# A change to a kernel

A Trainium2 kernel in raw Bass. Each change is traced through the code before it is run; then its result is given, and at the end why.

## The inputs

The reference program's inputs, by name, type and shape:

~~~text
L0_attn_x: float32 [4, 1024, 128]
L0_attn_qkv_w: float32 [128, 384]
L0_attn_qkv_b: float32 [384]
L0_attn_out_w: float32 [128, 128]
L0_attn_out_b: float32 [128]
L0_ffn_router_w: float32 [8, 128]
L0_ffn_rg: float32 [8, 128, 512]
L0_ffn_ru: float32 [8, 128, 512]
L0_ffn_rd: float32 [8, 512, 128]
L0_ffn_sg: float32 [128, 1024]
L0_ffn_su: float32 [128, 1024]
L0_ffn_sd: float32 [1024, 128]
L1_attn_ln_gamma: float32 [128]
L1_attn_ln_beta: float32 [128]
L1_attn_Wq: float32 [128, 128]
L1_attn_bq: float32 [128]
L1_attn_Wk: float32 [128, 128]
L1_attn_bk: float32 [128]
L1_attn_Wv: float32 [128, 128]
L1_attn_bv: float32 [128]
L1_attn_Wo: float32 [128, 128]
L1_attn_bo: float32 [128]
L1_attn_mu: float32 [1, 1, 1, 1]
L1_ffn_wqkv: float32 [2, 128, 1536]
L1_ffn_q_scale: float32 [2, 64]
L1_ffn_k_scale: float32 [2, 64]
L1_ffn_wo: float32 [2, 512, 128]
L1_ffn_ln_g: float32 [2, 128]
L1_ffn_ln_b: float32 [2, 128]
L1_ffn_w1: float32 [2, 128, 682]
L1_ffn_b1: float32 [2, 682]
L1_ffn_w2: float32 [2, 341, 128]
L1_ffn_b2: float32 [2, 128]
L2_attn_g: float32 [1]
L2_attn_uv_w: float32 [640, 128]
L2_attn_gamma: float32 [2, 128]
L2_attn_beta: float32 [2, 128]
L2_attn_w_rel: float32 [255]
L2_attn_o_w: float32 [128, 256]
L2_attn_res_scale: float32 [128]
L2_ffn_router_w: float32 [8, 128]
L2_ffn_wg: float32 [8, 128, 512]
L2_ffn_wu: float32 [8, 128, 512]
L2_ffn_wd: float32 [8, 512, 128]
L3_attn_Wq: float32 [128, 128]
L3_attn_Wk: float32 [128, 128]
L3_attn_Wv: float32 [128, 128]
L3_attn_Wb: float32 [16, 128]
L3_attn_Wo: float32 [128, 128]
L3_attn_conv_q: float32 [128, 4]
L3_attn_conv_k: float32 [128, 4]
L3_attn_conv_v: float32 [128, 4]
L3_attn_o_norm_w: float32 [8]
L3_ffn_W1: float32 [128, 512]
L3_ffn_b1: float32 [512]
L3_ffn_quantum_phases: float32 [512]
L3_ffn_quantum_weights_real: float32 [512]
L3_ffn_quantum_weights_imag: float32 [512]
L3_ffn_W2: float32 [512, 128]
L3_ffn_b2: float32 [128]
~~~

## The kernel

This version passes the check below. Parts that the changes do not touch are left out, as marked.

~~~python
from contextlib import ExitStack
import numpy as np
import concourse.bass as bass
from concourse import mybir
F32 = mybir.dt.float32
BF16 = mybir.dt.bfloat16
I32 = mybir.dt.int32
ALU = mybir.AluOpType
ACT = mybir.ActivationFunctionType
AX = mybir.AxisListType.X
NT = 4096
NC = 32
NB = 4
T = 1024
CAP = 640
SLOTS = 8 * CAP
S8 = 8.0 ** -0.5
LAST = "last"
class Signal:
    def __init__(self, sem):
        self.sem, self.n, self.at = sem, 0, {}
    def up(self, key=None, by=1):
        self.n += by
        self.at[key] = self.n
        return self.sem, by
class Rehearsal:
    def then_inc(self, sem, by):
        return self
# ... lines 29 to 35 stand in the diff
        self.op, self.met, self.real = op, met, real
    def wait_ge(self, signal, key=LAST):
        if key is LAST:
            count = signal.n
        else:
            count = signal.at[key] if self.real else signal.at.get(key, 0)
        if self.met.get(signal, 0) < count:
            self.met[signal] = count
            if self.real:
                self.op.wait_ge(signal.sem, count)
class Banks:
    def __init__(self):
        self.of, self.until = {}, {}
    def take(self, e, bank, key, *until):
        for signal, event in self.until.get(bank, ()):
            e.wait_ge(signal, event)
# ... lines 52 to 69 left out
    def sb(self, shape, dt=F32, c=None):
        self.n += 1
        return (c or self.ctx).enter_context(self.nc.sbuf_tensor(f"t{self.n}", shape, dt))
# ... lines 73 to 108 left out
def program(nc, a, out):
    ctx = ExitStack()
    with ctx:
        core = Core(nc, ctx)
        sb, dram, stage, sig = core.sb, core.dram, core.stage, core.sig
        PS = ctx.enter_context(nc.psum_tensor("PS", [128, 8, 512], F32))
        PM, PV, SC = sig("pe_products"), sig("pe_weighted"), sig("pe_scores")
        AC, PW = sig("act_done"), sig("act_weights")
        DV, DG = sig("dve_done"), sig("dve_gated")
        PO = sig("pool_done")
# ... lines 119 to 138 left out
        def norm_dve(e, src, dst, eps, tag, counted=False):
            if not counted:
                for c in range(NC):
                    e.op.bn_stats(stats[:, c, :], src[:, c, :]).then_inc(*DV.up())
                e.wait_ge(DV)
            for c in range(NC):
                e.op.bn_aggr(mv[:, c, :], stats[:, c, :]).then_inc(*DV.up())
# ... lines 146 to 148 left out
            e.op.reciprocal(rs[:], rs[:]).then_inc(*DV.up())
# ... lines 150 to 153 left out
            for c in range(0, NC, 2):
                e.op.tensor_scalar(dst[:, c, :], src[:, c, :], rs[:, c:c + 1], nm[:, c:c + 1], ALU.mult,
                                   ALU.add).then_inc(*DV.up((tag, c)))
        def norm_act(e, src, dst, tag):
# ... lines 158 to 160 left out
            for c in range(1, NC, 2):
                e.op.activation(dst[:, c, :], src[:, c, :], ACT.Identity, bias=nm[:, c:c + 1],
                                scale=rs[:, c:c + 1]).then_inc(*AC.up((tag, c)))
        def turn_pe(e, src, tag, ring, wait, evac, n=NC):
            for j in range(n // 4):
                wait(j)
                b = take(e, ring.next(), (tag, "turn", j), *[(s, (tag, "turned", j)) for s in evac(j)])
                for k in range(4):
                    t = e.op.transpose(PS[:, b, k * 128:(k + 1) * 128], src[:, 4 * j + k, :], ident[:])
# ... lines 170 to 180 left out
        def turn_dve_scaled(e, dst, tag, scale, bias, n=NC):
            for j in range(n // 4):
                e.wait_ge(PM, (tag, "turn", j))
                e.op.tensor_scalar(dst[:, 512 * j:512 * j + 512], PS[:, bank((tag, "turn", j)), :], scale, bias,
# ... lines 185 to 189 left out
        def norm_stage(src, dst, eps, tag, turned=None, load=None, scale=None, bias=None, counted=False,
# ... lines 191 to 193 left out
            def pe(e):
# ... lines 195 to 199 left out
                turn_pe(e, dst, tag, Ring(*range(8)), wait, only_dve if scale is not None else alternate)
            def act(e):
                norm_act(e, src, dst, tag)
                if turned is not None and scale is None:
                    turn_act(e, turned, tag)
            def dve(e):
                if load:
                    e.wait_ge(LD, "x")
                norm_dve(e, src, dst, eps, tag, counted)
                if turned is None:
                    return
                if scale is None:
                    turn_dve(e, turned, tag)
                else:
                    turn_dve_scaled(e, turned, tag, scale, bias)
            stage(pe=pe if turned is not None else None, act=act, dve=dve, sp=sp if load else also_sp,
                  pool=pool)
        def attention(first, wq, wk, wv, bq, bk, bvb, wo, extra, load, row, mix=None, also=None):
            with ExitStack() as c:
                KP = 48
# ... lines 220 to 222 left out
                NU = 2 * NB
                TILES = ((0, 3), (3, 3), (6, 2))
                Qx = [sb([128, 4, T], BF16, c) for _ in range(2)]
                Kx = [sb([128, 4, T], BF16, c) for _ in range(2)]
                Vx = [sb([128, 8, 16, 9], F32, c) for _ in range(2)]
                part = [[sb([128, 512], BF16, c) for _ in range(3)] for _ in range(2)]
                QF = sb([128, 512], F32, c)
                R1 = sb([128, 512], F32, c)
                P = [sb([128, 4 if first else 8, 512], F32, c) for _ in range(4)]
                OS = sb([128, 512], F32, c)
                ATT = sb([128, 8, 128], F32, c)
                ATT_T = [sb([128, 512], F32, c) for _ in range(2)]
                rc = sb([128, 2, 2, 4], F32, c)
                if first:
                    MX = [sb([128, 2, 8], F32, c) for _ in range(2)]
                    M = sb([128, 2, 8], F32, c)
                    MP = sb([128, 2, 2, 8], F32, c)
# ... lines 240 to 245 stand in the diff
                    RB = sb([128, NR, 2, 128], F32, c)
                qD = dram([2, NB, 3, 128, T], BF16)
                ONES = sig("ones_in")
                SENT = [sig("parts_out0"), sig("parts_out1")]
                HEADS = [sig("heads_in0"), sig("heads_in1")]
                MOUT = sig("max_out")
                MIN = [sig("max_in0"), sig("max_in1")]
                HEAD0 = [sig("first_pair_in0"), sig("first_pair_in1")]
                first_parts = (part, [[P[3][:, y, 256 * x:256 * x + 256].bitcast(BF16) for y in range(3)]
                                      for x in range(2)])
                consts = [P[3][0:3, y, 0:256].bitcast(BF16) for y in ((3,) if first else (4, 5, 6, 7))]
                QS = ((QF, P[0][:, 0, :]), (P[0][:, 2, :], P[1][:, 0, :]))
                RS = ((R1, P[0][:, 1, :]), (P[0][:, 3, :], P[1][:, 1, :]))
                W = (wq, wk)
                BB = (bq, bk)
                NX = len(wq)
                PVB, MISC = 6, 7
                def order():
# ... lines 264 to 266 left out
                        if i:
                            yield "split", 0, (i - 1) // 2, (i - 1) % 2
                    yield "split", 0, 1, 1
                    for kq in range(2):
                        yield "v", 0, kq
                    yield "fetch", 0
                    if row is not None:
                        yield "bias",
                    if first:
                        for p in range(2):
                            for qc in range(8):
                                yield "max", p, qc
                            yield "parts", p
                            yield "send", p
                    for p in range(NP):
                        for k in range(8):
# ... lines 283 to 288 stand in the diff
                                if k or p:
                                    yield ("pv", p, k - 1) if k else ("pv", p - 1, 7)
                                if k == 0 and 2 <= p + 1 < NP:
                                    yield "parts", p + 1
                                if k == 1 and 2 <= p + 1 < NP:
                                    yield "send", p + 1
                            else:
                                for ti in range(3):
                                    yield "tile", p, k // 4, k % 4, ti
                                    if ti == 0 and (k > 5 or k < 2 and p):
                                        yield "pv", p if k > 1 else p - 1, 2 * ((k + 2) % 8) + 1
                                    if ti == 2 and (k > 4 or k == 0 and p):
                                        yield "pv", p if k else p - 1, 2 * ((k + 3) % 8)
                                if k == 1 and p:
                                    yield "evac", p - 1
                            if k == 3 and p:
# ... lines 305 to 317 left out
                def spread(p, k):
                    b, i = p // 8, p % 8
                    if i == 0 and b and k >= 4:
                        yield ("turn", "proj")[k % 2], b - 1, (k - 4) // 2
                    if b + 1 < NB and i in (1, 2, 3) and k in (2, 5, 7):
                        f = 3 * (i - 1) + (2, 5, 7).index(k)
                        if f < 4 * NX:
                            q = f // NX
                            yield "qk", b + 1, q // 2, q % 2, f % NX
                            if f % NX == NX - 1:
                                yield "split", b + 1, q // 2, q % 2
                    if b + 1 < NB and i == 5 and k in (5, 7):
                        yield "v", b + 1, (k - 5) // 2
                def taken(p, k):
                    if k < 0:
                        p, k = p - 1, 7
                    return p and k == 3 or any(True for _ in spread(p, k))
# ... lines 335 to 340 stand in the diff
                    if p:
                        e.wait_ge(HEADS[p // 4 % 2], p // 4)
                    else:
                        for side in range(2):
                            e.wait_ge(HEAD0[side], 0)
                RANKS = ((0, 0, 0, 1, 1, 2), (0, 1, 2, 0, 1, 0))
                def first_rows(e, side, qi, hf):
                    e.wait_ge(PO, ("split", 0, qi, hf))
                    for j, p3 in enumerate(RANKS[qi]):
                        lo, ns = 64 * side + 8 * j, slice(512 * hf, 512 * hf + 512)
                        e.op.dma_start((Qx, Kx)[qi][0][lo:lo + 8, 0, ns],
                                       first_parts[qi][hf][p3][64 * side:64 * side + 8, :]).then_inc(*HEAD0[side].up(0, 16))
                def const_rows(e):
                    e.wait_ge(DV, "ones")
                    for u in range(2):
                        for lo in (KP, 64 + KP):
                            for x, (dst, src, n) in enumerate(
                                    ((Kx, consts[0], 2),) if first else
                                    ((Kx, consts[0], 1), (Kx, consts[1], 1), (Kx, consts[2], 1), (Qx, consts[3], 3))):
                                at = lo + x % 3
                                e.op.dma_start(dst[u][at:at + n, :, :].rearrange("p h (a n) -> p (h a) n", a=2),
                                               src[0:n, :].unsqueeze(1).broadcast_to([n, 8, 512])).then_inc(
                                    *ONES.up("ones", 16))
                def mate(p):
                    return p + 2 if p + 2 < NP else None
                def loaded(e):
                    if load:
                        e.wait_ge(LD, "w")
                    else:
                        e.wait_ge(LD)
                def pe(e):
                    n = 0
                    ring = Ring(4, 5, MISC) if first else Ring(MISC)
                    early = Ring(0, 1, 2, 3)
                    ends = Ring(4, 5) if first else Ring(0, 3)
                    loaded(e)
                    def maxima(p, qc, side, hf):
                        j, lo = p % 4, 64 * side
# ... lines 379 to 387 stand in the diff
                        j, lo = p % 4, 64 * side
                        return e.op.matmul(PS[:, bk, :], Kx[p // 4 % 2][lo:lo + rows, j, kb * 128:kb * 128 + 128],
                                           Qx[p // 4 % 2][lo:lo + rows, j, hf * 512:hf * 512 + 512], start=True,
                                           stop=True)
                    for what, *i in order():
                        if what == "qk":
                            b, qi, hf, x = i
                            bm = early.next() if b == 0 else ring.next()
                            take(e, bm, (what, *i), (DV, (what, *i)))
                            e.op.matmul(PS[:, bm, :], W[qi][x], XT[:, b * T + hf * 512:b * T + hf * 512 + 512],
                                        start=True, stop=True).then_inc(*PM.up((what, *i)))
                        elif what == "v":
                            b, kq = i
                            bm = take(e, ring.next(), (what, *i), (DV, (what, *i)))
                            for k in range(4):
                                x0 = b * T + (4 * kq + k) * 128
# ... lines 404 to 406 left out
                        elif what == "max":
                            p, qc = i
                            for hf in range(2):
                                for side in range(2):
                                    maxima(p, qc, side, hf)
# ... lines 412 to 417 left out
                        elif what == "step":
# ... lines 419 to 422 left out
                            for side in range(2):
                                for hf in range(2):
                                    bs = take(e, ring.next(), (what, p, k, side, hf), (PW, (p, k, side, hf)))
                                    score(bs, p, k, side, hf).then_inc(*SC.up((p, k, side, hf)))
                                    if mate(p) is not None:
                                        maxima(mate(p), k, 1 - side, hf)
# ... lines 429 to 447 left out
                        elif what == "pv":
# ... lines 449 to 457 left out
                            for side in range(2):
                                for hf in range(2):
                                    gq = 32 * (2 * side + hf)
                                    x = 2 * hf + side
                                    src = P[(8 * p + kb) % 4][:, x, :] if first else P[kb // 2][:, 4 * (kb % 2) + x, :]
                                    t = e.op.matmul(PS[gq:gq + 9, PVB, :], Vx[p // 8 % 2][:, kb, 8 * side + p % 8, :],
                                                    src, start=kb == 0, stop=kb == 7)
# ... lines 465 to 488 left out
                def act(e):
# ... lines 490 to 495 left out
                    for what, *i in order():
# ... lines 497 to 500 left out
                        elif what == "split" and i[0] == 0:
                            b, qi, hf = i
                            e.wait_ge(DV, ("less", qi, hf))
                            e.op.copy(first_parts[qi][hf][1][:], QS[qi][hf][:]).then_inc(*AC.up(("middle", qi, hf)))
                            if qi or hf:
                                first_rows(e, 1, (2 * qi + hf - 1) // 2, 1 - hf)
                            if qi and hf:
                                first_rows(e, 1, 1, 1)
                        elif what == "step":
                            p, k = i
                            x = 8 * p + k
                            if x > 3:
                                e.wait_ge(PV, ((x - 4) // 8, (x - 4) % 8))
                            elif x == 3:
                                third_free(e)
                            for side in range(2):
                                for hf in range(2):
# ... lines 518 to 523 stand in the diff
                            bk = 3 * (n % 2)
                            n += 1
                            e.wait_ge(SC, (what, *i))
                            if ps:
                                x = 12 * p + 3 * blk + ti
                                dst = SGM[x % 3][:, 0:nu, :]
                                if x > 2:
                                    e.wait_ge(DG, ((x - 3) // 12, (x - 3) // 3 % 4, (x - 3) % 3))
                            else:
                                dst = P[blk][:, u0:u0 + nu, :]
                                if p:
                                    e.wait_ge(PV, (p - 1, 2 * blk + 1))
                                elif blk == 3 and ti == 0:
                                    third_free(e)
                            if gated(p, ps):
                                t = e.op.activation(dst, PS[:, bk:bk + nu, :], ACT.Sigmoid, scale=S8)
                            else:
                                t = e.op.activation(dst, PS[:, bk:bk + nu, :], ACT.Exp, scale=S8)
# ... lines 542 to 548 left out
                def dve(e):
                    def then():
                        e.wait_ge(DV)
                        return e.op
                    e.op.memset(PS[:, PVB, :], 0.0).then_inc(*DV.up("zeroed"))
                    e.op.memset(consts[-1][0:2 if first else 3, :], 1.0).then_inc(*DV.up("ones"))
                    def minus_mu():
                        nmu, mu, parts = extra
                        e.op.tensor_scalar(nmu, mu, -1.0 / S8, None, ALU.mult).then_inc(*DV.up())
                        for x in range(3):
                            then().tensor_copy(parts[:, x:x + 1], nmu).then_inc(*DV.up())
                            if x < 2:
                                then().tensor_tensor(nmu, nmu, parts[:, x:x + 1], ALU.subtract).then_inc(*DV.up())
                        e.wait_ge(DV)
                        for x in range(3):
                            e.op.tensor_copy(consts[x][0:1, :], parts[0:1, x:x + 1].broadcast_to([1, 512])).then_inc(
                                *DV.up("ones"))
                    loaded(e)
                    def maxima(p, qc, side):
# ... lines 568 to 573 stand in the diff
                    for what, *i in order():
                        if what == "qk":
                            b, qi, hf, x = i
                            bb = BB[qi][x]
                            e.wait_ge(PM, (what, *i))
                            if b == 0:
                                src = PS[:, bank((what, *i)), :]
                                if first:
                                    e.op.scalar_tensor_tensor(
                                        out=(QS, RS)[x][qi][hf][:], in0=src, scalar=bb,
                                        in1=extra[x][:, hf * 512:hf * 512 + 512], op0=ALU.add,
                                        op1=ALU.mult).then_inc(*DV.up((what, *i)))
                                    if x:
                                        then().tensor_tensor(QS[qi][hf][:], QS[qi][hf][:], RS[qi][hf][:], ALU.add).then_inc(
                                            *DV.up(("sum", qi, hf)))
                                else:
                                    e.op.tensor_scalar(QS[qi][hf][:], src, bb, None, ALU.add).then_inc(
# ... lines 591 to 603 left out
                        elif what == "split" and i[0] == 0:
                            b, qi, hf = i
                            e.wait_ge(AC, ("high", qi, hf))
                            e.op.tensor_tensor(QS[qi][hf][:], QS[qi][hf][:], first_parts[qi][hf][0][:],
                                               ALU.subtract).then_inc(*DV.up(("less", qi, hf)))
# ... lines 609 to 624 left out
                        elif what == "max":
                            p, qc = i
                            for side in range(2):
                                maxima(p, qc, side)
                        elif what == "step":
                            p, k = i
                            if mate(p) is not None:
                                for side in range(2):
                                    maxima(mate(p), k, 1 - side)
                        elif what == "parts":
                            p, = i
                            then().tensor_scalar(M[:], MX[p % 2][:], -1.0, None, ALU.mult).then_inc(
# ... lines 637 to 662 left out
                        elif what == "divide":
# ... lines 664 to 666 left out
                            then().reciprocal(rc[:], view[:, :, :, :, 8]).then_inc(*DV.up())
# ... lines 668 to 683 left out
                        elif what == "proj":
# ... lines 685 to 687 left out
                            if row is not None:
# ... lines 689 to 695 left out
                def pool(e):
                    def then():
                        e.wait_ge(PO)
                        return e.op
                    for x in Vx:
                        e.op.memset(x[:], 0.0).then_inc(*PO.up())
                    e.wait_ge(PO)
                    for x in Vx:
                        e.op.memset(x[:, :, :, 8:9], 1.0).then_inc(*PO.up("vz"))
                    if mix:
                        e.wait_ge(GYS[0])
                        e.wait_ge(GYS[1])
                    for what, *i in order():
                        if what == "bias":
                            loaded(e)
                            if also:
                                e.wait_ge(DV, "also")
                            e.op.tensor_tensor(X[:], X[:], bc3(row[:]), ALU.add).then_inc(*PO.up("bias"))
                        elif what == "row":
                            ch, = i
                            if ch < NC:
# ... lines 717 to 722 stand in the diff
                            if b == 0:
                                e.wait_ge(AC, ("middle", qi, hf))
                                pt = first_parts[qi][hf]
                                e.op.tensor_tensor(pt[2][:], QS[qi][hf][:], pt[1][:], ALU.subtract).then_inc(
                                    *PO.up(("split", b, qi, hf)))
                                continue
                            e.wait_ge(DV, ("qk", b, qi, hf, NX - 1))
                            if first:
                                then().tensor_tensor(QF[:], QF[:], R1[:], ALU.add).then_inc(*PO.up())
                            if b == 1:
                                for side in range(2):
                                    e.wait_ge(HEAD0[side], 0)
                            if qi:
                                e.wait_ge(SENT[hf], (b, 0, hf))
                            else:
                                e.wait_ge(SENT[hf], (b - 1, 1, hf))
# ... lines 739 to 743 left out
                def sp(e):
# ... lines 745 to 751 left out
                    for what, *i in order():
# ... lines 753 to 766 left out
                        elif what == "fetch":
# ... lines 768 to 774 left out
                            for qi, rank in enumerate(RANKS):
                                dst = (Qx, Kx)[qi][u % 2]
                                for side in range(2):
                                    h0, h1 = 64 * side + 32 * (u % 2) + 8 * own, 64 * side + 32 * (u % 2) + 32
                                    for j, p3 in enumerate(rank):
                                        lo = 64 * side + 8 * j
                                        e.op.dma_start(dst[lo:lo + 8, own:4, :],
                                                       qD[qi, b, p3, h0:h1, :].rearrange("(h d) t -> d h t", d=8)
                                                       ).then_inc(*HEADS[u % 2].up(u, 16))
                            if u == 0 and first:
                                const_rows(e)
                        elif what == "send":
# ... lines 787 to 793 left out
                            for side in range(2):
                                lo = 64 * side + KP
                                e.op.dma_start(Qx[p // 4 % 2][lo:lo + 2, p % 4, :], mD[p, side]).then_inc(
# ... lines 797 to 804 left out
        NR = 8
        GR = [sig(f"row_in{i}") for i in range(NR)]
        SENT = sig("rows_sent")
        def row_stats(e, ch):
            e.wait_ge(DV)
            e.op.bn_stats(stats[:, ch, :], X[:, ch, :]).then_inc(*DV.up())
        class Mixture:
# ... lines 812 to 821 left out
            def consts(self, e):
                for t, src in ((self.rw, a[self.router]), (self.pri, a["prio"]), (self.tri, a["tri"]),
                               (self.ones, a["ones"]), (self.tok, a["tok"])):
                    e.op.dma_start(t[:], src).then_inc(*RT.up("route", 16))
# ... lines 826 to 833 left out
            def bits_pool(self, e):
                for r, bit in enumerate(range(28, -1, -2)):
                    for k in range(3):
                        e.op.memset(self.bits[:, r, k:k + 1], (k + 1) << bit).then_inc(*PO.up("bits"))
            def weights(self, e, x):
                w, i = self.ws[x % self.slots], x % self.slots
                for t, name in zip(w, self.names):
                    src = a[self.pre + name][x]
                    if t is w[2]:
                        src = src.rearrange("(k p) h -> p k h", p=128)
                    e.op.dma_start(t[:], src).then_inc(*self.WE[i].up(x, 16))
# ... lines 845 to 858 left out
            def route_pe(self, e):
# ... lines 860 to 870 left out
                def flip(key, *tiles):
                    e.wait_ge(DV, key)
                    for i, x in enumerate(tiles):
# ... lines 874 to 897 left out
            def route_act(self, e):
# ... lines 899 to 901 left out
                e.wait_ge(DV, "less")
                e.op.activation(self.E1[:], self.LG[:], ACT.Exp).then_inc(*AC.up("exp"))
            def route_dve(self, e):
# ... lines 905 to 909 left out
                def then():
                    e.wait_ge(DV)
                    return e.op
# ... lines 913 to 928 left out
                if not self.second:
                    e.wait_ge(AC, "mean_root")
                    then().reciprocal(m[:], m[:]).then_inc(*DV.up())
                    then().tensor_tensor(LG[:], LG[:], bc(m), ALU.mult).then_inc(*DV.up())
                then().tensor_reduce(p1[:], LG[:], AX, ALU.max).then_inc(*DV.up())
                then().tensor_tensor(LG[:], LG[:], bc(p1), ALU.subtract).then_inc(*DV.up("less"))
# ... lines 935 to 937 left out
                then().reciprocal(m[:], m[:]).then_inc(*DV.up())
# ... lines 939 to 957 left out
                then().reciprocal(m[:], m[:]).then_inc(*DV.up())
# ... lines 959 to 981 left out
                else:
# ... lines 983 to 986 left out
                    for r, bit in enumerate(range(28, -1, -2)):
# ... lines 988 to 991 left out
                        for k in range(3):
                            e.op.tensor_scalar(GE[k], WT, zf[:, k:k + 1], None, ALU.is_ge, ALU.add,
                                               accum_out=cnt[:, 0, k:k + 1]).then_inc(*DV.up(("count", bit)))
# ... lines 995 to 1028 left out
                for k, K in enumerate((K1, K2)):
                    yield
                    dst, src, w = self.picks[k]
# ... lines 1032 to 1039 left out
                    then().tensor_copy(src[:], m[:]).then_inc(*DV.up())
                    then().tensor_tensor(m[:], m[:], p1[:], ALU.add).then_inc(*DV.up())
                    then().tensor_copy(dst[:], m[:]).then_inc(*DV.up("picks"))
            def send(self, e):
                e.wait_ge(GZ, "zeros")
                for ch in range(NC):
                    for dst, src, w in self.picks:
# ... lines 1047 to 1049 left out
            def gather(self, e, RB, ch, S=DV):
                if ch >= NR:
                    e.wait_ge(S, ("row", ch - NR))
                for k, (dst, src, w) in enumerate(self.picks):
                    e.op.indirect_dma_start(
                        RB[:, ch % NR, k, :], None, GY,
                        bass.IndirectOffsetOnAxis(ap=src[:, ch:ch + 1], axis=0)).then_inc(*GR[ch % NR].up(ch, 16))
            def combine_pool(self, e, RB, ch):
                y = RB[:, ch % NR]
                e.wait_ge(GR[ch % NR], ch)
                for k, (dst, src, w) in enumerate(self.picks):
# ... lines 1061 to 1064 left out
            def combine(self, e, RB, ch):
                e.wait_ge(GR[ch % NR], ch)
                for k, (dst, src, w) in enumerate(self.picks):
                    e.wait_ge(DV)
                    e.op.scalar_tensor_tensor(out=X[:, ch, :], in0=RB[:, ch % NR, k, :], scalar=w[:, ch:ch + 1],
# ... lines 1070 to 1176 left out
        def shared_expert(mix, sg, su, sd, load):
            nf = 8
            with ExitStack() as c:
# ... lines 1180 to 1193 left out
                def pe(e):
# ... lines 1195 to 1198 left out
                    for what, j, f in order():
# ... lines 1200 to 1210 left out
                        elif what == "down":
                            b = take(e, ring2.next(), ("d", j), (DV, ("x", j)))
                            for k in range(4):
                                for f in range(nf):
                                    e.wait_ge(DV, (j, f))
                                    t = e.op.matmul(PS[:, b, k * 128:(k + 1) * 128],
                                                    H[j % 2][:, f, k * 128:(k + 1) * 128], sd[:, f, :], start=f == 0,
# ... lines 1218 to 1249 left out
        def norm_twice(gb, load):
            with ExitStack() as c:
# ... lines 1252 to 1258 left out
                def act(e):
# ... lines 1260 to 1264 left out
                    for ch in range(1, NC, 2):
                        e.op.activation(XA[:, ch, :], X[:, ch, :], ACT.Identity, bias=n2[:, ch:ch + 1],
                                        scale=r2[:, ch:ch + 1]).then_inc(*AC.up(("xa", ch)))
                def dve(e):
                    def then():
                        e.wait_ge(DV)
                        return e.op
                    for ch in range(NC):
                        e.op.bn_aggr(mv[:, ch, :], stats[:, ch, :]).then_inc(*DV.up())
                    then().tensor_scalar(rs[:], mv[:, :, 1], 1e-5, None, ALU.add).then_inc(*DV.up("var"))
                    e.wait_ge(AC, "root")
                    e.op.reciprocal(rs[:], rs[:]).then_inc(*DV.up())
# ... lines 1277 to 1282 left out
                    then().reciprocal(r2[:], r2[:]).then_inc(*DV.up())
# ... lines 1284 to 1292 left out
        class LocalLoads:
# ... lines 1294 to 1298 left out
            def load(self, e):
                e.op.dma_start(self.wqkv[:], a["L1_ffn_wqkv"][0]).then_inc(*self.W1.up("w", 16))
                e.op.dma_start(self.xp[:], a["xpos"]).then_inc(*self.XB.up("w", 16))
                for l in range(2):
                    for i, nme in enumerate(("q", "k")):
# ... lines 1304 to 1306 left out
        def local_layers(ahead):
# ... lines 1308 to 1312 left out
            with ExitStack() as c0:
# ... lines 1314 to 1348 left out
                def load_ffn(e, l):
# ... lines 1350 to 1352 left out
                    for k, n in enumerate(sizes):
# ... lines 1354 to 1361 left out
                def local_attention(l):
# ... lines 1363 to 1365 left out
                    with ExitStack() as c:
# ... lines 1367 to 1513 left out
                        def act(e):
# ... lines 1515 to 1521 left out
                            for what, n in rounds(("proj", 1), ("v", 1), ("root", 2), ("pT", 5), ("scores", 4), ("qkT", 3),
# ... lines 1523 to 1548 left out
                                elif what == "scores":
# ... lines 1550 to 1552 left out
                                    for h in (0, 2, 4, 6, 1, 3, 5, 7):
                                        e.op.activation(PB[i][:, h, :], PS[:, SB + h % 2, 128 * (h // 2):128 * (h // 2) + 128],
                                                        ACT.Exp, bias=mx[i][:, h:h + 1],
                                                        accum_out=su[i][:, h:h + 1]).then_inc(*AC.up(("exp", n, h)))
# ... lines 1557 to 1568 left out
                        def dve(e):
                            def then():
                                e.wait_ge(DV)
                                return e.op
# ... lines 1573 to 1586 left out
                            for what, n in rounds(("cos", 1), ("scores", 4), ("lengths", 3), ("pT", 5), ("y", 6), ("add", 1),
# ... lines 1588 to 1608 left out
                                elif what == "lengths":
                                    if n % 2 == 0:
# ... lines 1611 to 1613 left out
                                        then().reciprocal(r[:], r[:]).then_inc(*DV.up(("lengths", n // 2)))
# ... lines 1615 to 1621 left out
                                elif what == "scores":
# ... lines 1623 to 1625 left out
                                    e.op.tensor_reduce(
                                        mx[i][:].rearrange("p (a b) -> p b a", b=2),
                                        PS[:, SB:SB + 2, :].rearrange("p b (a n) -> p b a n", a=4), AX, ALU.max,
                                        negate=True).then_inc(*DV.up(("max", n)))
                                elif what == "share":
                                    e.wait_ge(AC, ("exp", n, 7))
                                    e.op.reciprocal(su[i][:], su[i][:]).then_inc(*DV.up(("share", n)))
# ... lines 1633 to 1638 left out
                                elif what == "stats":
                                    if n > 31 - 5 and n < 30:
                                        b = n - 27
                                        e.wait_ge(SHIFT[b], "rows")
                                        for ch in range(8 * b, 8 * b + 8):
                                            e.op.bn_stats(stats[:, ch, :], HK[:, ch, :]).then_inc(*DV.up())
                                        e.wait_ge(DV)
                                        for ch in range(8 * b, 8 * b + 8):
                                            e.op.bn_aggr(mv[:, ch, :], stats[:, ch, :]).then_inc(*DV.up())
# ... lines 1648 to 1682 left out
                def local_ffn(l):
                    with ExitStack() as c:
# ... lines 1685 to 1707 left out
                        def pe(e):
                            ring, ring2 = Ring(*range(6)), Ring(6, 7)
                            e.wait_ge(W3)
                            for what, j, k in order():
# ... lines 1712 to 1730 left out
                                elif what == "down":
                                    b = take(e, ring2.next(), ("d", j), (DV, ("y", j)))
                                    for q in range(4):
                                        for k, n in enumerate(sizes):
# ... lines 1735 to 1739 left out
                        def act(e):
# ... lines 1741 to 1744 left out
                            for what, j, k in order():
                                if what == "norm":
                                    for ch in (4 * j + 1, 4 * j + 3):
                                        e.op.activation(HK[:, ch, :], HK[:, ch, :], ACT.Identity, bias=nm[:, ch:ch + 1],
                                                        scale=rs[:, ch:ch + 1]).then_inc(*AC.up(("norm", j)))
                                elif what == "turn":
                                    if j % 2:
                                        e.wait_ge(PM, ("turn", j))
                                        e.op.activation(HT[:, 512 * j:512 * j + 512], PS[:, bank(("turn", j)), :],
                                                        ACT.Identity, bias=gl[:, 1:2], scale=gl[:, 0:1]).then_inc(
# ... lines 1755 to 1762 left out
                        def dve(e):
                            e.wait_ge(SHIFT[3])
                            for ch in range(24, NC):
                                e.op.bn_stats(stats[:, ch, :], HK[:, ch, :]).then_inc(*DV.up())
                            e.wait_ge(DV)
                            for ch in range(24, NC):
                                e.op.bn_aggr(mv[:, ch, :], stats[:, ch, :]).then_inc(*DV.up())
# ... lines 1770 to 1772 left out
                            e.op.reciprocal(rs[:], rs[:]).then_inc(*DV.up())
# ... lines 1774 to 1825 left out
        def layer_two():
            sc = 128.0 ** -0.5
            with ExitStack() as c:
# ... lines 1829 to 1841 left out
                with ExitStack() as c1:
                    XS = sb([128, NC, 128], c=c1)
                    sv, cc = sb([128, NC], c=c1), sb([128, NC], c=c1)
                    def sp(e):
# ... lines 1846 to 1848 left out
                        for t, src in ((w, a["L2w"]), (gam, a["L2g"]), (rope, a["rope2"].rearrange("k p t -> p k t")),
# ... lines 1850 to 1852 left out
                            e.op.dma_start(t[:], src).then_inc(*GC.up("w", 16))
# ... lines 1854 to 1862 left out
                    def act(e):
# ... lines 1864 to 1867 left out
                        for ch in range(1, NC, 2):
                            e.op.activation(XN[:, ch, :], X[:, ch, :], ACT.Identity, bias=nm[:, ch:ch + 1],
                                            scale=rs[:, ch:ch + 1]).then_inc(*AC.up(("xn", ch)))
                        turn_act(e, XT, "xn")
                        e.wait_ge(DV, "cc")
                        for ch in range(1, NC, 2):
                            e.wait_ge(AC, ("xn", ch))
                            e.op.activation(XS[:, ch, :], XN[:, ch, :], ACT.Copy, scale=cc[:, ch:ch + 1]).then_inc(
                                *AC.up(("xs", ch)))
                        turn_act(e, XST, "xs")
                    def dve(e):
                        def then():
                            e.wait_ge(DV)
                            return e.op
                        for ch in range(NC):
                            e.op.bn_aggr(mv[:, ch, :], stats[:, ch, :]).then_inc(*DV.up())
                        then().tensor_scalar(rs[:], mv[:, :, 1], 1e-5, None, ALU.add).then_inc(*DV.up("var"))
                        e.wait_ge(AC, "root")
                        e.op.reciprocal(rs[:], rs[:]).then_inc(*DV.up())
# ... lines 1887 to 1895 left out
                        then().reciprocal(cc[:], cc[:]).then_inc(*DV.up())
# ... lines 1897 to 1905 left out
                def unit(bs):
                    route = bs[0] == 0
                    last = bs[-1]
                    with ExitStack() as c1:
# ... lines 1910 to 1918 left out
                        else:
                            RB = sb([128, NR, 2, 128], c=c1)
# ... lines 1921 to 1983 left out
                        def pe(e):
# ... lines 1985 to 1989 left out
                            for what, b, jb in order():
# ... lines 1991 to 1993 left out
                                elif what in ("base", "u"):
                                    for x, q in enumerate((0, 128) if what == "u" else (512, 640)):
# ... lines 1996 to 2035 left out
                        def act(e):
                            for what, b, jb in order():
# ... lines 2038 to 2058 left out
                                elif what == "score":
# ... lines 2060 to 2063 left out
                                    for hf in range(2):
                                        o = kr[:, 512 * hf:512 * hf + 512]
                                        if jb < 2 and hf:
                                            e.wait_ge(DV, ("edge", b, jb))
                                            t = e.op.activation(o, tmp[jb][:], ACT.Relu, scale=sc)
                                        else:
                                            e.wait_ge(PM, ("s", b, jb, hf))
                                            t = e.op.activation(o, PS[:, bank(("s", b, jb, hf)), :], ACT.Relu,
                                                                scale=sc, bias=w254[:, 0:1])
# ... lines 2073 to 2076 left out
                            def then():
                                e.wait_ge(DV)
                                return e.op
# ... lines 2080 to 2139 left out
        def delta_net(ffn):
# ... lines 2141 to 2145 left out
            with ExitStack() as c:
# ... lines 2147 to 2158 left out
                with ExitStack() as c1:
# ... lines 2160 to 2190 left out
                    def sp(e):
                        for n, (k, b) in enumerate(work):
# ... lines 2193 to 2218 left out
                    def pe(e):
# ... lines 2220 to 2224 left out
                        def squares(n, src):
                            k, b = work[n]
                            e.wait_ge(AC, ("square", n))
                            for hf in range(2):
                                t = e.op.matmul(PS[32 * b:32 * b + 32, 4 + hf, :], BO[:, 0, :],
                                                src[:, 512 * hf:512 * hf + 512], start=True, stop=True)
# ... lines 2231 to 2241 left out
                        for n, (k, b) in enumerate(work):
# ... lines 2243 to 2269 left out
                    def act(e):
                        e.wait_ge(CW)
                        for k in range(3):
                            for j in (1, 3):
                                e.op.activation(DG[:, k, j, :], ident[:], ACT.Copy, scale=cv[:, k, j:j + 1]).then_inc(
                                    *AC.up("diagonals"))
                        ffn.theta_act(e)
                        for n, (k, b) in enumerate(work):
# ... lines 2278 to 2316 left out
                    def dve(e):
                        def then():
                            e.wait_ge(DV)
                            return e.op
# ... lines 2321 to 2357 left out
                        then().reciprocal(NH, NH).then_inc(*DV.up("root"))
# ... lines 2359 to 2406 left out
                MAGIC, TURN, FW = ffn.MAGIC, ffn.TURN, ffn.FW
# ... lines 2408 to 2412 left out
                NEAR = 1 - 2e-6
# ... lines 2414 to 2427 left out
                for b, g in enumerate((22, 23, 25, 26)):
# ... lines 2429 to 2535 left out
                def act(e):
# ... lines 2537 to 2556 left out
                    def turns(i):
                        e.wait_ge(PM, ("h", i))
                        e.op.activation(RT[:], PS[:, REST, :], ACT.Identity, bias=wb[:, i % 4:i % 4 + 1],
                                        scale=0.1 * TURN).then_inc(*AC.up(("turned", i)))
                        e.op.activation(DA, ident[:], ACT.Copy, scale=A[:, i % 4:i % 4 + 1]).then_inc(*AC.up())
# ... lines 2562 to 2565 left out
                    def sine(i):
                        e.wait_ge(PM, ("r", i))
                        e.op.activation(ST, PS[:, REST, :], ACT.Sin, bias=wbs[:, i % 4:i % 4 + 1],
                                        scale=0.1 * NEAR).then_inc(*AC.up(("sin", i)))
                    def relu(i):
# ... lines 2571 to 2574 left out
                        e.op.activation(hidden_rows(j, k), PS[:, HID, :].rearrange("p (q n) -> p q n", q=4), ACT.Relu,
# ... lines 2576 to 2580 left out
                    e.op.activation(DC[:], ident[:], ACT.Copy, scale=-1 / (0.1 * TURN)).then_inc(*AC.up("diagonals"))
# ... lines 2582 to 2623 left out
                def dve(e):
                    def then():
                        e.wait_ge(DV)
                        return e.op
# ... lines 2628 to 2639 left out
                    def root(x):
                        rs_ = RS[:, :, PIECES[x][0]:PIECES[x][1]]
                        e.wait_ge(AC, ("root", x))
                        then().reciprocal(rs_, rs_).then_inc(*DV.up(("recip", x)))
# ... lines 2644 to 2721 left out
                    def then():
                        e.wait_ge(PO)
                        return e.op
# ... lines 2725 to 2729 left out
        class LastFfn:
            MAGIC = 12582912.0
            PI = 3.1415925
            TURN = 1 / (2 * np.pi)
# ... lines 2734 to 2763 left out
            def theta_dve(self, e):
                MAGIC, PI, TURN = self.MAGIC, self.PI, self.TURN
# ... lines 2766 to 2770 left out
                def then():
                    e.wait_ge(DV)
                    return e.op
# ... lines 2774 to 2793 left out
        with ExitStack() as c:
# ... lines 2795 to 2800 left out
            with ExitStack() as c1:
                mix = Mixture(c, c1, "L0_ffn_", ("rg", "ru", "rd"), "L0r", False, 8)
                sg, su, sd = sb([128, 1024], c=c1), sb([128, 1024], c=c1), sb([128, 8, 128], c=c1)
                def load_x(e):
# ... lines 2805 to 2808 left out
                    for t, src in ((sg, a["L0_ffn_sg"]), (su, a["L0_ffn_su"]),
                                   (sd, a["L0_ffn_sd"].rearrange("(k p) h -> p k h", p=128))):
                        e.op.dma_start(t[:], src).then_inc(*SH.up("w", 16))
                    mix.zeros(e)
                norm_stage(X, XN, 1e-5, "n0", XT, load_x, pool=mix.zero_pool)
                def load_first(e):
                    for x in range(8):
                        mix.weights(e, x)
                    for t, src in ((w, a["L0w"]), (bqk, a["L0b"]), (cs_, a["rope0"].rearrange("k p t -> p k t")),
# ... lines 2818 to 2820 left out
                        e.op.dma_start(t[:], src).then_inc(*LD.up("w", 16))
                shared_expert(mix, sg, su, sd, load_first)
# ... lines 2823 to 2829 left out
        with ExitStack() as c0:
            ahead = LocalLoads(c0)
            with ExitStack() as c:
# ... lines 2833 to 2838 left out
                def load_second(e):
                    e.op.dma_start(gb[:], a["L1p"]).then_inc(*LD.up("w", 16))
                    for t, src in ((w, a["L1w"].rearrange("k p f -> p k f")),
                                   (bv, a["L1_attn_bv"].unsqueeze(0).broadcast_to([128, 128])),
                                   (row, a["L1_attn_bo"].unsqueeze(0).broadcast_to([128, 128]))):
                        e.op.dma_start(t[:], src).then_inc(*LD.up("w", 16))
# ... lines 2845 to 2941 left out
~~~

## The check

Each version is built for the chip and then run in the instruction-level simulator with its race detector on. The run must end, and the outputs must be finite and agree with the reference within bounds. A version can fail by a data race, a semaphore race, a deadlock, NaN or inf, wrong values, a read of memory that it has not written, or a refusal by the build. The simulator fills memory that was never written with NaN and refuses most reads of bytes that still belong to an earlier tile. The race detector takes semaphore waits and drains, with what follows from them, as order. Queue order serves between TensorE's matmuls and transposes, except in the row-tile case below; on another engine it does not order a compute instruction's write after an earlier compute instruction's read, whatever the distance. It also counts as data races, when nothing orders them, two engines on one PSUM bank and 32-partition quadrant, reads included; two matmuls from different row tiles of one tiling mode into one bank and quadrant; and two Pool instructions in which different Q7 cores both read or both write the same 16 partitions, the cores being counted from each operand's start partition. A wait on an engine's compute instruction covers its earlier compute instructions. Most reads of SBUF or PSUM bytes last written under another tensor's name are refused, padding included.

## Change 1, to the kernel above

~~~diff
--- before.py
+++ after.py
@@ -29,7 +29,7 @@
     def nothing(self, *args, **kw):
         return self
     matmul = transpose = activation = copy = mul = memset = tensor_copy = tensor_scalar = nothing
-    tensor_tensor = scalar_tensor_tensor = tensor_reduce = bn_stats = bn_aggr = reciprocal = nothing
+    tensor_tensor = scalar_tensor_tensor = tensor_reduce = tensor_tensor_reduce = bn_stats = bn_aggr = reciprocal = nothing
     dma_start = indirect_dma_start = nothing
 class Lane:
     def __init__(self, op, met, real):
@@ -240,6 +240,8 @@
                     ML = sb([128, 2, 8], BF16, c)
                     mrow = sb([32, 128], BF16, c)
                     mD = dram([NP, 2, 2, T], BF16)
+                    NQ = [sb([128, 4, 2, 128], BF16, c) for _ in range(2)]
+                    RD = [sb([128, 512], F32, c) for _ in range(2)]
                 else:
                     SGM = [sb([128, 3, 512], F32, c) for _ in range(3)]
                 if mix:
@@ -283,6 +285,8 @@
                             if p % 4 == 0 and k == 0 and p // 4 + 1 < NU:
                                 yield "fetch", p // 4 + 1
                             if first:
+                                if p % 4 == 1 and k == 0 and p // 4 + 1 < NU:
+                                    yield "negate", p // 4 + 1
                                 if k == 1 and p:
                                     yield "evac", p - 1
                                 yield "step", p, k
@@ -335,6 +339,12 @@
                 def fills(p, k, ti):
                     return 2 <= k <= 4 and (ti == 2 or not taken(p, k - 1)) or (
                         k == 5 and ti < 2 and not taken(p, 4))
+                HALVED = (0, 3)
+                def halved(p, qc):
+                    return p > 3 and qc in HALVED
+                def halved_before(p, qc):
+                    x = HALVED.index(qc)
+                    return (p, HALVED[x - 1]) if x else (p - 1, HALVED[-1])
                 def gated(p, ps):
                     return ps != p % 2
                 def rows_in(e, p):
@@ -379,9 +389,16 @@
                         if hf == 0:
                             take(e, 2 * side, ("max", p, qc, side), (DV, ("max", p, qc, side)))
                             rows_in(e, p)
+                        less = hf == 1 and halved(p, qc)
                         t = e.op.matmul(PS[:, 2 * side + hf, :],
                                         Qx[p // 4 % 2][lo:lo + KP, j, qc * 128:qc * 128 + 128],
-                                        Kx[p // 4 % 2][lo:lo + KP, j, hf * 512:hf * 512 + 512], start=True, stop=True)
+                                        Kx[p // 4 % 2][lo:lo + KP, j, hf * 512:hf * 512 + 512], start=True,
+                                        stop=not less)
+                        if less:
+                            e.wait_ge(PO, ("negate", p // 4))
+                            t = e.op.matmul(PS[:, 2 * side + 1, :],
+                                            NQ[p // 4 % 2][lo:lo + KP, j, HALVED.index(qc), :],
+                                            Kx[p // 4 % 2][lo:lo + KP, j, 0:512], start=False, stop=True)
                         if hf:
                             t.then_inc(*PM.up(("max", p, qc, side)))
                     def score(bk, p, kb, side, hf, rows=KS):
@@ -518,6 +535,13 @@
                                     e.wait_ge(SC, (p, k, side, hf))
                                     e.op.activation(P[x % 4][:, 2 * hf + side, :], PS[:, bank((what, p, k, side, hf)), :], ACT.Exp,
                                                     scale=S8).then_inc(*PW.up((p, k, side, hf)))
+                                if mate(p) is not None and halved(mate(p), k):
+                                    m, sd = mate(p), 1 - side
+                                    e.wait_ge(PM, ("max", m, k, sd))
+                                    if (m, k) != (4, HALVED[0]):
+                                        e.wait_ge(DV, ("max", *halved_before(m, k), sd))
+                                    e.op.activation(RD[sd][:], PS[:, 2 * sd + 1, :], ACT.Relu).then_inc(
+                                        *AC.up(("more", m, k, sd)))
                         elif what == "tile":
                             p, ps, blk, ti = i
                             u0, nu = TILES[ti]
@@ -568,6 +592,13 @@
                         e.wait_ge(PM, ("max", p, qc, side))
                         if p > 1:
                             e.wait_ge(DV, ("neg", p - 2))
+                        if halved(p, qc):
+                            e.wait_ge(AC, ("more", p, qc, side))
+                            e.op.tensor_tensor_reduce(
+                                out=RD[side][:], in0=PS[:, 2 * side, :], in1=RD[side][:], scale=1.0, scalar=-3e38,
+                                op0=ALU.add, op1=ALU.max,
+                                accum_out=MX[p % 2][:, side, qc:qc + 1]).then_inc(*DV.up(("max", p, qc, side)))
+                            return
                         e.op.tensor_reduce(MX[p % 2][:, side, qc:qc + 1],
                                            PS[:, 2 * side:2 * side + 2, :].rearrange("p a n -> p (a n)"), AX,
                                            ALU.max).then_inc(*DV.up(("max", p, qc, side)))
@@ -717,6 +748,15 @@
                                 mix.gather(e, RB, ch, PO)
                             if ch > 3:
                                 mix.combine_pool(e, RB, ch - 4)
+                        elif what == "negate":
+                            u, = i
+                            e.wait_ge(HEADS[u % 2], u)
+                            for lo in (0, 64):
+                                src = Qx[u % 2][lo:lo + KP, :, :].rearrange("p h (q t) -> p h q t", q=8)
+                                for x, qc in enumerate(HALVED):
+                                    t = e.op.tensor_scalar(NQ[u % 2][lo:lo + KP, :, x, :], src[:, :, qc, :], -1.0, None,
+                                                           ALU.mult)
+                                    t.then_inc(*PO.up(("negate", u)))
                         elif what == "split":
                             b, qi, hf = i
                             pt = part[hf]
~~~

### Trace

1. The hunks, in order.
- Hunk 1: `Rehearsal` gains the name `tensor_tensor_reduce`.
- Hunk 2: under `first`, new SBUF tensors `NQ[0..1]` ([128, 4, 2, 128] bf16) and `RD[0..1]` ([128, 512] fp32).
- Hunk 3: `order()` yields `("negate", p // 4 + 1)` at `p % 4 == 1`, `k == 0`.
- Hunk 4: `HALVED = (0, 3)`, `halved`, `halved_before`.
- Hunk 5: PE `maxima` adds a second matmul into bank `2 * side + 1` from `NQ` and `Kx`, after a wait on `PO`.
- Hunk 6: ACT runs Relu from bank `2 * sd + 1` into `RD[sd]`; waits on `PM`, `DV`; raises `AC`.
- Hunk 7: DVE `tensor_tensor_reduce` from bank `2 * side` and `RD[side]` into `RD[side]` and `MX`; waits on `AC`.
- Hunk 8: Pool writes `NQ[u % 2]` from `Qx[u % 2]`, partitions 0:48 and 64:112; raises `PO`.

2. Space. `NQ` is 4·2·128·2 = 2048 bytes each, `RD` 2048 bytes each: 8 KiB more per partition. With `first`, `Qx` and `Kx` take 32 KiB, `P` 32 KiB, `Vx` 9 KiB. The outer tensors are left out, so no total can be formed.

3. Indices. `NU = 8`; the definition of `NP` is left out, and `b = p // 8` with `NB = 4` points to 32. Negate runs at p = 1 (u = 1), p = 5 (u = 2), up to p = 25 (u = 7); at p = 29, u = 8 fails `< NU`. `NQ[u % 2]` is first read for m = 4u, qc = 0, in step (4u − 2, 0): (2, 0) for u = 1, (26, 0) for u = 7. Each negate precedes its first use by one p. Unit 0 has no negate, and `p > 3` keeps m = 2, 3 off `NQ`. PE reads partitions `lo:lo + KP`, exactly those that Pool writes, after `e.wait_ge(PO, ("negate", p // 4))`; that key holds the count of the fourth Pool instruction.

4. Arithmetic. Bank 2·side holds Q·K0; bank 2·side+1 holds Q·K1 − Q·K0 after `start=False`. Q·K0 + relu(Q·K1 − Q·K0) = max of the two, and `op1=ALU.max` reduces over 512 columns from −3e38. Negation in bf16 is exact. Can another `start=True` clear the bits between the two matmuls? They stand back to back in `maxima`, and the wait between them issues no matmul. The sum accumulates as meant.

5. Is `NQ[u % 2]` rewritten while PE may still read the earlier unit? Negate u = 3 (p = 9) writes `NQ[1]`, last read by PE for m = 7, qc = 3, in step (5, 3). Pool waits only `e.wait_ge(HEADS[u % 2], u)`, on fetch 3, issued at (8, 0). That fetch overwrites `Qx[1]`, which the scores of p = 7 read, later on PE than step (5, 3). The waits of the fetch are left out; a wait there that covers the scores of p = 7 would cover the `NQ` reads too. The earlier Pool write of `NQ[1]` lies before those PE reads through the `PO` wait. The reverse, a fetch over `Qx[u % 2]` while Pool reads it: PE waits on negate u before maxima of 4u, which precede the scores of 4u+3, so the same unseen wait carries it. No printed line shows a fault here.

6. Does the "send" DMA touch what Pool reads? It writes `Qx[...][lo:lo + 2]` with `lo = 64 * side + KP`: partitions 48, 49, 112, 113. Pool reads 0:48 and 64:112. The bytes are disjoint.

7. Banks 0 to 3 between ACT and DVE. Step (2, 0), side 0, sd = 1: ACT waits `PM ("max", 4, 0, 1)`, raised on the second matmul, and reads bank 3. DVE waits `PM` and `AC ("more", 4, 0, 1)` and reads bank 2 only. PE retakes the pair at (2, 1) through `take(..., (DV, ("max", p, qc, side)))`, and that DVE instruction lies behind ACT's read. One PSUM tensor input on the DVE instruction, `in0`, is within the limit that the Trainium skill, "PSUM — Partial Sum Buffer", states.

8. `RD[sd]` reuse. (4, 0) has no predecessor and skips the wait; (4, 3) waits on DV (4, 0); (5, 0) on (4, 3); (31, 3) on (31, 0). Each rewrite follows the DVE instruction that read and wrote it. `MX` keeps its wait on `("neg", p - 2)`, placed above the new branch.

9. A cycle? PE in step (p, k): side 0 scores alternating by `hf` with the maxima for sd = 1, then side 1 scores alternating with the maxima for sd = 0. The ring (4, 5, 7) makes the fourth score wait on `PW` of the first. ACT: two Exp, Relu for sd = 1 (needs `PM` of sd = 1, issued before the side 1 scores), two Exp, Relu for sd = 0. DVE waits on those in the same order; ACT waits on DV only for an earlier step. Pool's negate needs a fetch issued one p earlier. Every wait points backwards. Relu is in every table set, so no reload stands between it and Exp.

10. The four Pool instructions of one negate, in order: I1 (lo 0, x 0), I2 (lo 0, x 1), I3 (lo 64, x 0), I4 (lo 64, x 1). Between them stand only `then_inc`; `then()` is not called. The check counts two Pool instructions as a race where different Q7 cores both read or both write the same 16 partitions, cores counted from each operand's start partition. I1 and I2: core 0 on 0–15, core 1 on 16–31, core 2 on 32–47, for both operands, the same cores each time. I3 and I4: core 0 on 64–79, core 1 on 80–95, core 2 on 96–111, again equal. I2 against I3: partitions 0–47 and 64–111 share nothing. Within the negate the rule is not met.

11. Neighbours on Pool. Every other printed Pool instruction (`memset` of `Vx`, the "bias" add on `X`, the split on `pt`, `QS`, `QF`, `R1`) spans partitions from 0, where 64–79 belong to core 4, 80–95 to core 5, 96–111 to core 6. I3 and I4 reach those partitions with cores 0 to 2. The rule speaks of partitions, not of bytes or tensors. The Trainium skill, "GPSIMD Engine Reference", warns that consecutive Pool instructions are no barrier between cores.
First negate, (1, 0): before it Pool issued the `"vz"` memsets, the splits of b = 0 and "bias" where `row` is given. The last of these, split (0, 1, 1) or "bias", is a full-width read and write. Before I3 Pool waits only on `HEADS[1]`. That orders it only if fetch 1 on SP follows a `PO` wait; those lines are left out. SP's `first_rows` may wait on split (0, 1, 1), but no printed line waits on "bias".
After it: `spread(1, 5)` gives f = 1 and, with NX = 2, split (1, 0, 0), whose first instruction goes through `then()`, a wait on all of `PO`. That side closes. Negate u = 3 at (9, 0) and u = 2 at (5, 0): the last earlier Pool work of u = 2 is the split at (3, 5), f = 7, and `HEADS[0]` for unit 2 reads `qD` of b = 1, sent after those splits, which orders it.

12. Legality. `tensor_tensor_reduce` is new to this kernel; its operands are fp32, `out` equals `in1` exactly, `accum_out` is [128, 1]. The Trainium skill does not say whether this form builds. Pool's `tensor_scalar` has SBUF operands only, three free dims at most, starting at partitions 0 and 64.

13. Weighing. Values, banks and `RD` close on printed lines. The open access is I3 and I4 at the first negate: cores 0 to 2 on partitions 64–111, with no printed `PO` wait after the earlier full-width Pool instructions, above all "bias", which no printed line awaits. It holds only if `row` is given in this call or SP's waits miss the last split, and both are unseen. A refusal of the new DVE instruction would come earlier but nothing printed supports it. The forecast is a data race under the Pool core rule at negate u = 1, with a pass as the next likeliest outcome.

Verdict before the run: it fails with a data race (chance of passing: 38 in 100).

### Result

The version failed with a data race.

~~~text
RaceCondition: Serialization hazard (Pool instruction with Q7 core 0 reading SBUF partitions 64-79 then Pool instruction with Q7 core 4 reading SBUF partitions 64-79): the earlier instruction is Pool instruction #84 and engine Pool is only synchronized with Pool instructions through #79 when the current instruction issues; two Q7 cores both reading, or both writing, the same 16 SBUF partitions at the same time can corrupt data and hang the Pool engine (seen on trn2 hardware). Make the Pool engine wait for the earlier instruction's completion before it issues the current one.
Earlier instruction:
I-12037 :  PL TensorScalarPtr out=[dt.bfloat16@t113_set+65664:[[1024, 48], [256, 4], [1, 128]]] in=[dt.bfloat16@t83_set+262528:[[4096, 48], [1024, 4], [1, 128]], -1] op0=AluOpType.mult reverse0=False op1=AluOpType.bypass reverse1=False apply_transpose=False is_tensor_scalar_addr=False is_scalar_tensor_tensor=False is_tensor_tensor_scan=False negate_second_output=False  update:S[pool_done]++1
Current instruction:
I-12040 :  PL DMACopy out=[dt.float32@t116_set:[[2048, 128], [1, 128]]] in=[dt.float32@scr11_set:[[128, 5121], [1, 128]], dt.int32@t19_set:[[32, 128], [1, 1]], R[Pool_last_index_12038]] queue=qPoolDynamic mode=Copy oob_is_err=True cce_op=AluOpType.bypass single_packet=False ant_dge_precooked=False  update:S[row_in0]+=16
~~~

## Trying a fix

The earlier instruction, #84, writes `NQ` at 65664 = 64·1024 + 128 and reads `Qx` at 262528 = 64·4096 + 384: `lo` 64, `x` 1, `qc` 3, so Q7 core 0 reads partitions 64-79. The current one is the indirect DMA of `mix.gather`, whose 128 indices give partitions 64-79 to core 4. Pool is synchronized only through #79. Step 11 saw the shifted cores but took the side after the negate as closed, passing over the "row" gathers. The change's `for lo in (0, 64)` on Pool set it off. A repair that keeps these shifted operands on Pool must order neighbours on both sides. Waits on `PO` would not cover a gather, which raises `GR`, ahead of a later negate. One span from partition 0 would read rows the "send" DMA writes. DVE has no such cores, so the negation moves there.

~~~diff
--- before.py
+++ after.py
@@ -396,5 +396,5 @@
                                         stop=not less)
                         if less:
-                            e.wait_ge(PO, ("negate", p // 4))
+                            e.wait_ge(DV, ("negate", p // 4))
                             t = e.op.matmul(PS[:, 2 * side + 1, :],
                                             NQ[p // 4 % 2][lo:lo + KP, j, HALVED.index(qc), :],
@@ -658,4 +658,12 @@
                             for side in range(2):
                                 maxima(p, qc, side)
+                        elif what == "negate":
+                            u, = i
+                            e.wait_ge(HEADS[u % 2], u)
+                            for lo in (0, 64):
+                                src = Qx[u % 2][lo:lo + KP, :, :].rearrange("p h (q t) -> p h q t", q=8)
+                                for x, qc in enumerate(HALVED):
+                                    e.op.tensor_scalar(NQ[u % 2][lo:lo + KP, :, x, :], src[:, :, qc, :], -1.0, None,
+                                                       ALU.mult).then_inc(*DV.up(("negate", u)))
                         elif what == "step":
                             p, k = i
@@ -749,13 +757,4 @@
                             if ch > 3:
                                 mix.combine_pool(e, RB, ch - 4)
-                        elif what == "negate":
-                            u, = i
-                            e.wait_ge(HEADS[u % 2], u)
-                            for lo in (0, 64):
-                                src = Qx[u % 2][lo:lo + KP, :, :].rearrange("p h (q t) -> p h q t", q=8)
-                                for x, qc in enumerate(HALVED):
-                                    t = e.op.tensor_scalar(NQ[u % 2][lo:lo + KP, :, x, :], src[:, :, qc, :], -1.0, None,
-                                                           ALU.mult)
-                                    t.then_inc(*PO.up(("negate", u)))
                         elif what == "split":
                             b, qi, hf = i
~~~

Pool keeps no instruction of the change, so its core mapping is as before. PE waits on `DV` for the fourth negation. DVE has already waited on `PM` for every maximum of unit u − 2 before it rewrites `NQ[u % 2]`. Its `HEADS` wait points to a fetch one p earlier, so no cycle is seen. Space is unchanged. The remaining risks are the unseen waits of the fetch and a later fault in the fused DVE maximum, which the first failure could have hidden. Chance of passing: 80 in 100.

The patched version passed the check.

The run confirms that the negation on DVE closes the reported race, and that the fused DVE maximum builds and gives values within bounds; the patched version was not run on a chip. The patch cures the fault by removing the shifted Q7 cores and adds no wait on Pool. It gives up the overlap of Pool's negation with DVE's work, since DVE now waits on `HEADS` and issues four more instructions per unit. No other printed Pool operand needs mending.

## Why change 1 failed

The rule comes from the check and the message: two Q7 cores both reading, or both writing, the same 16 partitions need a completion wait or an explicit drain between them, whatever the tensors, and the cores are counted from each operand's start partition.

In the kernel before the change, the printed Pool operands all start at partition 0, so each group of partitions always had the same core.

The message reports corruption and hangs on trn2.

The trace in hindsight. Right rule, wrong pair: the trace blamed "bias" or the last split before the negate; the message names a gather after it. Steps 10 and 11 decided the outcome, and step 10 holds.

Step 11 is false in "That side closes": it tested only the split's `then()`. Its list "Every other printed Pool instruction" omits the printed `gather`. The same omission leaves "the last earlier Pool work of u = 2 is the split at (3, 5)" unsupported: `combine_pool` waits on `GR` four rows behind, so the newest gathers can still be open at a later negate. Step 13 inherits the wrong pair.

Steps 3 and 5 rested on left-out lines (`NP`, the fetch waits), as did step 11's "bias" doubt. The patched version takes the negation off Pool, so its run does not test that doubt. For the rewrite of `NQ`, DVE's own printed `PM` waits now give the order that step 5 sought in the fetch. Step 12's doubt is settled: `tensor_tensor_reduce` builds.

To carry over. When a change adds a Pool instruction, count the Q7 cores from the start partition of each of its operands, and compare them with those of the Pool instructions before and after it, indirect DMAs with an SBUF index operand included. Where different cores both read or both write the same 16 partitions, find a completion wait or an explicit drain between the two instructions. Where there is neither, add one, or move the work to an engine without Q7 cores.
